# A change to a kernel

A Trainium2 kernel in Tile for eight cores. Each change is traced through the code before it is run; then its result is given, and at the end why.

## The inputs

From the reference program:

~~~python
kernel_name = 'mk_adaln_d1_jaxref_r8_9622e4'
~~~

The reference program's inputs, by name, type and shape, before any split over the cores:

~~~text
L0_attn_input: bfloat16 [8, 512, 128]
L0_attn_qkv: bfloat16 [128, 3, 16, 64]
L0_attn_q_bias: bfloat16 [16, 64]
L0_attn_positional: bfloat16 [32, 16, 64]
L0_attn_out_kernel: bfloat16 [1024, 128]
L0_attn_out_bias: bfloat16 [128]
L0_ffn_Wg: bfloat16 [128, 16]
L0_ffn_bg: bfloat16 [16]
L0_ffn_W1: bfloat16 [16, 128, 512]
L0_ffn_b1: bfloat16 [16, 512]
L0_ffn_W2: bfloat16 [16, 512, 128]
L0_ffn_b2: bfloat16 [16, 128]
L0_c: bfloat16 [8, 128]
L0_wmod: bfloat16 [128, 768]
~~~

## The kernel

This version passes the check below.

~~~python
import contextlib
import numpy as np
import ml_dtypes
import concourse.bass as bass
import concourse.tile as tile
from concourse import mybir
BF = mybir.dt.bfloat16
F16 = mybir.dt.float16
F32 = mybir.dt.float32
I32 = mybir.dt.int32
ALU = mybir.AluOpType
AF = mybir.ActivationFunctionType
AX = mybir.AxisListType
S, D, NH, HS, NF = 512, 128, 16, 64, 32
NE, HID, CAP = 16, 512, 256
NT = 4
SLOT = 32
NOV = 15
NSLOT = 1024
QS = float((3.0 * D * HS * NH) ** -0.25)
OS = float((NH * HS * D) ** -0.25)
KAPPA = float(np.sqrt(2.0) * NF ** -0.5 * HS ** -0.5)
MAGIC = 12582912.0
OFF = [0, 512, 896, 1152]
UNITS = [[0], [1], [2, 3]]
def input_shard_spec():
    b = ("core_a", "core_b", "hbm")
    return {"L0_attn_input": (b, None, None), "L0_c": (b, None)}
def _tables():
    pos = np.arange(S, dtype=np.float64)[:, None]
    idx = np.arange(NF)[None, :]
    ang = pos * 1250 ** (-(idx // 2 * 2) / NF)
    sn, cs = np.sin(ang).T, np.cos(ang).T
    even = (np.arange(NF) % 2 == 0)[:, None]
    key = np.where(even, sn, cs)
    t1 = np.where(even, -cs, cs) * (KAPPA * QS)
    t2 = sn * (KAPPA * QS)
    one = np.ones((64, S))
    ta = np.concatenate([one, t1, t2])
    tb = np.concatenate([t1, t2, one])
    swap = np.zeros((128, 32))
    swap[np.arange(32), np.arange(32) ^ 1] = 1
    small = np.concatenate([np.eye(128), swap, np.triu(np.ones((128, 128)), 1)], axis=1)
    bf = ml_dtypes.bfloat16
    return small.astype(bf), np.concatenate([ta, tb], axis=1).astype(bf), np.concatenate([key, key]).astype(bf)
def kernel(tc, ins, outs):
    nc = tc.nc
    V, A, G, T, SY = nc.vector, nc.scalar, nc.gpsimd, nc.tensor, nc.sync
    out = outs[0]
    pid = G.partition_id()
    tabs = _tables()
    smalld = nc.inline_tensor(tabs[0], name="tsmall")
    rotd = nc.inline_tensor(tabs[1], name="trot")
    keyd = nc.inline_tensor(tabs[2], name="tkey")
    with (
        tc.tile_pool(name="sb", bufs=1) as sb,
        tc.tile_pool(name="wk", bufs=2) as wk,
        contextlib.ExitStack() as stack,
    ):
        ps = stack.enter_context(tc.tile_pool(name="ps", bufs=1, space=bass.MemoryType.PSUM))
        def pS():
            return ps.tile([128, 2, 512], F32, name="pS", tag="S", bufs=2)
        def pO(shape=(128, 512), dt=F32):
            return ps.tile(list(shape), dt, name="pO", tag="O", bufs=2)
        def pT(dt=F32, n=512):
            return ps.tile([128, n], dt, name="pT", tag="T", bufs=2)
        def tl(shape, dt, name):
            return sb.tile(shape, dt, name=name)
        warm = tl([128, 512], BF, "warm")
        V.memset(warm[:], 1.0)
        ones = warm[:, 0:128]
        scr = tl([128, 1], F32, "scr")
        A.activation(scr[:], warm[:, 0:1], AF.Exp)
        x = tl([128, NT, D], BF, "x")
        SY.dma_start(out=x[:], in_=ins["L0_attn_input"][0].rearrange("(t p) d -> p t d", p=128))
        cT = tl([128, 1], BF, "cT")
        A.dma_start(out=cT[:], in_=ins["L0_c"][:, :].rearrange("o d -> d o"))
        tab = tl([128, 288], BF, "tab")
        SY.dma_start(out=tab[:], in_=smalld[:, :])
        wmod = tl([128, 768], BF, "wmod")
        A.dma_start(out=wmod[:], in_=ins["L0_wmod"][:, :])
        qkv = tl([128, 3, 1024], BF, "qkv")
        def ldqkv(i):
            SY.dma_start(out=qkv[:, i, :], in_=ins["L0_attn_qkv"][:, i].rearrange("d n h -> d (n h)"))
        ldqkv(0)
        posn = tl([32, 1024], BF, "posn")
        A.dma_start(out=posn[:], in_=ins["L0_attn_positional"][:, :, :].rearrange("f n h -> f (n h)"))
        qbr = tl([8, 128], BF, "qbr")
        A.dma_start(out=qbr[:], in_=ins["L0_attn_q_bias"][:, :].rearrange("(g a) h -> g (a h)", a=2))
        ldqkv(1)
        rot = tl([128, 2, 512], BF, "rot")
        SY.dma_start(out=rot[:].rearrange("p a b -> p (a b)"), in_=rotd[:, :])
        NK = 3
        KA = [tl([128, 512], BF, f"KA{s}") for s in range(NK)]
        KB = [tl([128, 512], BF, f"KB{s}") for s in range(NK)]
        for s in range(NK):
            SY.dma_start(out=KA[s][64:128, :], in_=keyd[:, :])
            SY.dma_start(out=KB[s][0:64, :], in_=keyd[:, :])
            if s == 0:
                ldqkv(2)
        xr = tl([128, NT, D], BF, "xr")
        SY.dma_start(out=xr[:], in_=ins["L0_attn_input"][0].rearrange("(p t) d -> p t d", t=NT))
        ob = tl([128, D], BF, "ob")
        SY.dma_start(out=ob[:], in_=ins["L0_attn_out_bias"][:].unsqueeze(0).to_broadcast([128, D]))
        wo = tl([128, 8, D], BF, "wo")
        SY.dma_start(out=wo[:], in_=ins["L0_attn_out_kernel"][:, :].rearrange("(g p) d -> p g d", p=128))
        wg = tl([128, NE], BF, "wg")
        SY.dma_start(out=wg[:], in_=ins["L0_ffn_Wg"][:, :])
        bg = tl([1, NE], BF, "bg")
        SY.dma_start(out=bg[:], in_=ins["L0_ffn_bg"][:].unsqueeze(0))
        b1 = tl([128, HID], BF, "b1")
        G.memset(b1[:], 0.0)
        for k in range(4):
            SY.dma_start(out=b1[32 * k:32 * k + NE, :], in_=ins["L0_ffn_b1"][:, :])
        b2 = tl([NE, D], BF, "b2")
        SY.dma_start(out=b2[:], in_=ins["L0_ffn_b2"][:, :])
        w1 = tl([128, NE, 512], BF, "w1")
        w2 = tl([128, NE, 4, D], BF, "w2")
        def ldw(i):
            e0 = (i % 4) * 4
            if i < 4:
                SY.dma_start(out=w1[:, e0:e0 + 4, :], in_=ins["L0_ffn_W1"][e0:e0 + 4].rearrange("e d h -> d e h"))
            else:
                SY.dma_start(out=w2[:, e0:e0 + 4].rearrange("p e a b -> p e (a b)"), in_=ins["L0_ffn_W2"][e0:e0 + 4].rearrange("e (p c) d -> p e (c d)", c=4))
        ident = tab[:, 0:128]
        swap = tab[:, 128:160]
        triS = tab[:, 160:288]
        V1 = tl([128, NT, NH, 65], BF, "V1")
        G.memset(V1[:, :, :, 64:65], 1.0)
        onesf = tl([128, 16], F32, "onesf")
        G.memset(onesf[:], 1.0)
        half = tl([128, NT], F32, "half")
        G.memset(half[:], -0.5)
        fb = tl([1, 1], F32, "fb")
        G.memset(fb[:], 255.5)
        ioi = tl([128, NSLOT], I32, "ioi")
        G.iota(ioi[:], pattern=[[1, NSLOT]], base=0, channel_multiplier=0)
        pidi = tl([128, 8], I32, "pidi")
        G.iota(pidi[:], pattern=[[128, 8]], base=0, channel_multiplier=1)
        def moments(src, nm):
            st = wk.tile([128, NT, 6], F32, name="st" + nm, tag="lnst")
            mv = wk.tile([128, NT, 2], F32, name="mv" + nm, tag="lnmv")
            for t in range(NT):
                V.bn_stats(st[:, t, :], src[:, t, :])
            for t in range(NT):
                V.bn_aggr(mv[:, t, :], st[:, t, :])
            rs = wk.tile([128, NT], F32, name="rs" + nm, tag="lnrs")
            ve = wk.tile([128, NT], F32, name="ve" + nm, tag="lnve")
            G.tensor_scalar(ve[:], mv[:, :, 1], 1e-5, None, op0=ALU.add)
            G.tensor_tensor(rs[:], ve[:], half[:], op=ALU.pow)
            return mv, rs
        ET = mybir.EngineType
        man = tc.manual_schedule(engines={ET.PE, ET.Activation, ET.DVE, ET.Pool})
        man.__enter__()
        pw0 = pS()
        for _ in range(7):
            T.matmul(pw0[:, 0, :], lhsT=ones, rhs=warm[:], start=True, stop=True)
        th = tl([128, 1], F32, "th")
        A.activation(th[:], cT[:], AF.Tanh, scale=0.5)
        xh = tl([128, NT, D], BF, "xh")
        mva, rsa = moments(x, "a")
        sl = tl([128, 1], F32, "sl")
        V.tensor_scalar(sl[:], th[:], 1.0, 0.5, op0=ALU.add, op1=ALU.mult)
        sil = tl([128, 1], BF, "sil")
        V.tensor_tensor(sil[:], sl[:], cT[:], op=ALU.mult)
        pm = pT()
        for k in range(6):
            T.matmul(pm[:, k:k + 1], lhsT=wmod[:, k * 128:(k + 1) * 128], rhs=sil[:], start=True, stop=True)
        modc = tl([128, 6], F32, "modc")
        V.tensor_copy(modc[:], pm[:, 0:6])
        ca1 = tl([128, 2], F32, "ca1")
        V.tensor_scalar(ca1[:, 0:1], modc[:, 1:2], 1.0, None, op0=ALU.add)
        V.tensor_scalar(ca1[:, 1:2], modc[:, 4:5], 1.0, None, op0=ALU.add)
        for t in range(NT):
            V.tensor_scalar(xh[:, t, :], x[:, t, :], mva[:, t, 0:1], rsa[:, t:t + 1], op0=ALU.subtract, op1=ALU.mult)
        WQ = tl([128, 8, 2, 128], BF, "WQ")
        wqv = qkv[:, 0, :].rearrange("p (g a c) -> p g a c", a=2, c=64)
        G.tensor_copy(WQ[:, :, 0, 0:64], wqv[:, :, 0, :])
        G.tensor_copy(WQ[:, :, 1, 64:128], wqv[:, :, 1, :])
        ptq = pO((128, 1024), BF)
        wqT = tl([128, 8, 128], BF, "wqT")
        for g in range(8):
            T.transpose(ptq[:, g * 128:(g + 1) * 128], qkv[:, 0, g * 128:(g + 1) * 128], ident)
        A.copy(wqT[:, 0:4, :].rearrange("p a b -> p (a b)"), ptq[:, 0:512])
        ptp = pO((128, 1024), BF)
        for g in range(8):
            T.transpose(ptp[:, g * 64:g * 64 + 32], posn[:, g * 128:(g + 1) * 128], ident[0:32, 0:32])
            T.transpose(ptp[:, g * 64 + 32:g * 64 + 64], posn[:, g * 128:(g + 1) * 128], swap[0:32, :])
        T.transpose(ptp[:, 512:520], qbr[:], ident[0:8, 0:8])
        posT = tl([128, 8, 64], BF, "posT")
        A.copy(posT[:].rearrange("p a b -> p (a b)"), ptp[:, 0:512])
        ptr = pT(BF, 512)
        for t in range(NT):
            T.transpose(ptr[:, t * 128:(t + 1) * 128], xh[:, t, :], ident)
        V.tensor_copy(wqT[:, 4:8, :].rearrange("p a b -> p (a b)"), ptq[:, 512:1024])
        hT = tl([128, S], BF, "hT")
        V.tensor_scalar(hT[:], ptr[:], ca1[:, 0:1], modc[:, 0:1], op0=ALU.mult, op1=ALU.add)
        qbc = tl([128, 8], BF, "qbc")
        V.tensor_copy(qbc[:], ptp[:, 512:520])
        pw = pS()
        for g in range(8):
            for ab in range(2):
                r = slice(ab * 64, ab * 64 + 64)
                T.matmul(pw[:, ab, g * 64:(g + 1) * 64], lhsT=wqT[r, g, :], rhs=posT[r, g, :], start=True, stop=True)
        A.copy(WQ[:, :, 0, 64:128], pw[:, 0, :].rearrange("p (g c) -> p g c", g=8))
        V.tensor_copy(WQ[:, :, 1, 0:64], pw[:, 1, :].rearrange("p (g c) -> p g c", g=8))
        bc = tl([128, 2, 8], F32, "bc")
        V.tensor_scalar(bc[0:64, 0, :], qbc[0:64, :], 1.0 / QS, None, op0=ALU.mult)
        V.tensor_scalar(bc[64:128, 1, :], qbc[64:128, :], 1.0 / QS, None, op0=ALU.mult)
        pcb = pO()
        for g in range(8):
            T.matmul(pcb[64:128, g:g + 1], lhsT=posT[0:64, g, :], rhs=qbc[0:64, g:g + 1], start=True, stop=True)
            T.matmul(pcb[0:64, 8 + g:9 + g], lhsT=posT[64:128, g, :], rhs=qbc[64:128, g:g + 1], start=True, stop=True)
        V.tensor_scalar(bc[64:128, 0, :], pcb[64:128, 0:8], 1.0 / QS, None, op0=ALU.mult)
        V.tensor_scalar(bc[0:64, 1, :], pcb[0:64, 8:16], 1.0 / QS, None, op0=ALU.mult)
        KSC = QS * QS / 8.0
        def proj_v(t, hf, eng):
            pv_ = pT()
            T.matmul(pv_[:], lhsT=hT[:, t * 128:(t + 1) * 128], rhs=qkv[:, 2, hf * 512:(hf + 1) * 512], start=True, stop=True)
            eng(V1[:, t, hf * 8:(hf + 1) * 8, 0:64], pv_[:].rearrange("p (n h) -> p n h", h=64))
        def proj_q1(g, ab):
            pq = pT()
            T.matmul(pq[:], lhsT=WQ[:, g, ab, :], rhs=hT[:], start=True, stop=True)
            q = wk.tile([128, S], BF, name=f"Q{ab}", tag=f"Q{ab}", bufs=2)
            V.scalar_tensor_tensor(q[:], pq[:], bc[:, ab, g:g + 1], rot[:, ab, :], op0=ALU.add, op1=ALU.mult)
            return q
        def proj_k(g, direct):
            s = g % NK
            pk = pT()
            T.matmul(pk[:], lhsT=qkv[:, 1, g * 128:(g + 1) * 128], rhs=hT[:], start=True, stop=True)
            if direct:
                A.mul(KA[s][0:64, :], pk[0:64, :], KSC)
                V.tensor_scalar(KB[s][64:128, :], pk[64:128, :], KSC, None, op0=ALU.mult)
            else:
                k2 = wk.tile([128, S], BF, name="k2", tag="k2", bufs=2)
                A.mul(k2[:], pk[:], KSC)
                SY.dma_start(out=KA[s][0:64, :], in_=k2[0:64, :])
                SY.dma_start(out=KB[s][64:128, :], in_=k2[64:128, :])
        oT = tl([128, 8, S], BF, "oT")
        rinv = tl([128, 8, NT, 2], F32, "rinv")
        def newPT():
            return wk.tile([128, 2, 1280], BF, name="PT", tag="PT", bufs=2)
        def score_unit(g, Q, PT, u, negm=None):
            K = (KA[g % NK], KB[g % NK])
            sp = pS()
            n = 0
            for j in u:
                w = S - 128 * j
                for ab in range(2):
                    T.matmul(sp[:, ab, n:n + w], lhsT=K[ab][:, j * 128:(j + 1) * 128], rhs=Q[ab][:, j * 128:S], start=True, stop=negm is None)
                    if negm is not None:
                        T.matmul(sp[:, ab, n:n + w], lhsT=ident[0:2, ab:ab + 1].to_broadcast([2, 128]), rhs=negm[:, j * 128:S], start=False, stop=True)
                n += w
            o0 = OFF[u[0]]
            A.activation(PT[:, :, o0:o0 + n], sp[:, :, 0:n], AF.Exp)
            for j in u:
                blk = PT[:, :, OFF[j]:OFF[j] + 128]
                G.affine_select(blk, blk, pattern=[[0, 2], [1, 128]], compare_op=ALU.is_ge, fill=0.0, base=0, channel_multiplier=-1)
        def newON():
            return wk.tile([128, NT, 128], BF, name="oN", tag="oN", bufs=2)
        def pv_half(g, PT, oN, b):
            o = pO((128, 2, 2, 65))
            for ii in range(2):
                i = 2 * b + ii
                for ab in range(2):
                    for j in range(i + 1):
                        c0 = OFF[j] + (i - j) * 128
                        T.matmul(o[:, ii, ab, :], lhsT=PT[:, ab, c0:c0 + 128], rhs=V1[:, j, 2 * g + ab, :], start=(j == 0), stop=(j == i))
            norm_half(rinv[:, g, 2 * b:2 * b + 2, :], o, oN, b)
        def norm_half(ri, o, oN, b):
            V.reciprocal(ri, o[:, :, :, 64])
            dst = oN[:, 2 * b:2 * b + 2, :].rearrange("p i (a h) -> p i a h", a=2)
            V.tensor_tensor(dst, o[:, :, :, 0:64], ri.unsqueeze(3).to_broadcast([128, 2, 2, 64]), op=ALU.mult)
        def transp(g, oN, engs):
            pt = pT(BF, 512)
            n = len(engs)
            for h in range(n):
                i0, i1 = h * NT // n, (h + 1) * NT // n
                for i in range(i0, i1):
                    T.transpose(pt[:, i * 128:(i + 1) * 128], oN[:, i, :], ident)
                dst = oT[:, g, i0 * 128:i1 * 128]
                engs[h](dst, pt[:, i0 * 128:i1 * 128])
        def gates_a():
            pg = pT()
            for i, k in enumerate((2, 5)):
                T.matmul(pg[:, i * 128:(i + 1) * 128], lhsT=sil[:].to_broadcast([128, 128]), rhs=wmod[:, k * 128:(k + 1) * 128], start=True, stop=True)
            A.copy(graw[:], pg[:, 0:256])
        graw = tl([128, 256], F32, "graw")
        gsg = tl([128, 256], F32, "gsg")
        gmag = tl([128, 256], F32, "gmag")
        gab = tl([128, 2, 128], F32, "gab")
        wos = tl([128, 8, D], BF, "wos")
        gas = tl([128, D], F32, "gas")
        gob = tl([128, D], F32, "gob")
        gobh = tl([128, D], BF, "gobh")
        gobl = tl([128, D], BF, "gobl")
        iof = tl([128, NSLOT], F16, "iof")
        io16 = tl([128, 16], F32, "io16")
        rev16 = tl([128, 16], F32, "rev16")
        e32 = tl([128, 16], F32, "e32")
        e32m = tl([128, 16], F32, "e32m")
        pidf = tl([128, 8], F32, "pidf")
        E = tl([128, NSLOT], BF, "E")
        lmask = tl([128, 16], F32, "lmask")
        identh = tl([128, 128], F16, "identh")
        ctx = tl([128, 16], F32, "ctx")
        sbc = tl([128, 1], BF, "sbc")
        cvec = tl([128, 16], F32, "cvec")
        pidm = tl([128, 1], F32, "pidm")
        rmask = tl([128, 8], F32, "rmask")
        pidmi = tl([128, 1], I32, "pidmi")
        gsteps = [
            lambda: G.tensor_scalar(gsg[:], graw[:], 0.0, 2.0, op0=ALU.is_ge, op1=ALU.mult),
            lambda: G.tensor_scalar(gsg[:], gsg[:], -1.0, None, op0=ALU.add),
            lambda: G.tensor_tensor(gmag[:], graw[:], gsg[:], op=ALU.mult),
            lambda: G.tensor_scalar(gmag[:], gmag[:], 0.25, None, op0=ALU.max),
            lambda: G.tensor_tensor(gab[:].rearrange("p a b -> p (a b)"), gmag[:], gsg[:], op=ALU.mult),
            lambda: G.tensor_scalar(gas[:], gab[:, 0, :], QS * OS, None, op0=ALU.mult),
            lambda: G.tensor_tensor(wos[:, 0:4], wo[:, 0:4], gas[:].unsqueeze(1).to_broadcast([128, 4, D]), op=ALU.mult),
            lambda: G.tensor_tensor(wos[:, 4:8], wo[:, 4:8], gas[:].unsqueeze(1).to_broadcast([128, 4, D]), op=ALU.mult),
            lambda: G.tensor_tensor(gob[:], gab[:, 0, :], ob[:], op=ALU.mult),
            lambda: G.tensor_copy(gobh[:], gob[:]),
            lambda: G.tensor_tensor(gobl[:], gob[:], gobh[:], op=ALU.subtract),
            lambda: G.tensor_copy(iof[:, 0:512], ioi[:, 0:512]),
            lambda: G.tensor_copy(iof[:, 512:1024], ioi[:, 512:1024]),
            lambda: G.tensor_copy(io16[:], ioi[:, 0:16]),
            lambda: G.tensor_scalar(rev16[:], io16[:], -1.0, 16.0, op0=ALU.mult, op1=ALU.add),
            lambda: G.tensor_scalar(e32[:], io16[:], 32.0, -1.0, op0=ALU.mult, op1=ALU.add),
            lambda: G.tensor_scalar(e32m[:], io16[:], 32.0, -480.0, op0=ALU.mult, op1=ALU.add),
            lambda: (G.tensor_copy(pidf[:], pidi[:]), V.tensor_scalar(pidmi[:], pidi[:, 0:1], 31, None, op0=ALU.bitwise_and), G.tensor_copy(pidm[:], pidmi[:])),
            lambda: G.tensor_scalar(E[:, 0:512].rearrange("p (a b) -> p a b", b=SLOT), io16[:].unsqueeze(2).to_broadcast([128, 16, SLOT]), pidm[:, 0:1], None, op0=ALU.is_equal),
            lambda: G.memset(lmask[:, 0:8], 1.0),
            lambda: G.memset(lmask[:, 8:16], 0.0),
            lambda: G.tensor_copy(rmask[:], lmask[:, bass.ds(8 - pid, 8)]),
            lambda: G.memset(ctx[:, 0:1], 0.0),
            lambda: G.tensor_copy(sbc[:], modc[:, 3:4]),
            lambda: G.tensor_copy(identh[:], ident),
        ]
        def gstep(n):
            for _ in range(n):
                if gsteps:
                    gsteps.pop(0)()
        proj_k(0, True)
        Qn = [proj_q1(0, 0), proj_q1(0, 1)]
        proj_k(1, False)
        PTs, oNs = {}, {}
        for g in range(8):
            Q = Qn
            Qn = [None, None]
            PTs[g] = newPT()
            score_unit(g, Q, PTs[g], UNITS[0])
            if g >= 2:
                transp(g - 2, oNs[g - 2], [V.tensor_copy])
            if g < 7:
                Qn[0] = proj_q1(g + 1, 0)
            if g >= 1:
                oNs[g - 1] = newON()
                pv_half(g - 1, PTs[g - 1], oNs[g - 1], 0)
            elif g == 0:
                proj_v(0, 0, V.tensor_copy)
            score_unit(g, Q, PTs[g], UNITS[1])
            if g < 7:
                Qn[1] = proj_q1(g + 1, 1)
            if g >= 1:
                pv_half(g - 1, PTs[g - 1], oNs[g - 1], 1)
            elif g == 0:
                proj_v(1, 0, A.copy)
            score_unit(g, Q, PTs[g], UNITS[2])
            if g < 6:
                proj_k(g + 2, False)
            if g == 0:
                proj_v(2, 0, V.tensor_copy)
                proj_v(3, 0, A.copy)
            if 1 <= g < 5:
                proj_v(g - 1, 1, A.copy if g % 2 == 0 else V.tensor_copy)
            if g == 1:
                gates_a()
            gstep(4 if g else 0)
            ldw(g)
        py = pT()
        pyf = py[:]
        def residual():
            T.matmul(pyf, lhsT=ident, rhs=xr[:].rearrange("p a b -> p (a b)"), start=True, stop=False, skip_group_check=True)
            for gg in (gobh, gobl):
                T.matmul(pyf.rearrange("p (a b) -> p a b", b=D), lhsT=ones[0:1, :], rhs=gg[0:1, :].unsqueeze(1).to_broadcast([1, NT, D]), start=False, stop=False, skip_group_check=True)
        def outproj(g):
            for t in range(NT):
                T.matmul(pyf[:, t * 128:(t + 1) * 128], lhsT=oT[:, g, :].rearrange("p (q t) -> p t q", t=NT)[:, t, :], rhs=wos[:, g, :], start=False, stop=(g == 7), skip_group_check=True)
        x1 = tl([128, NT, D], F32, "x1")
        xh2 = tl([128, NT, D], BF, "xh2")
        pyv = pyf.rearrange("p (a b) -> p a b", b=D)
        residual()
        transp(6, oNs[6], [V.tensor_copy])
        oNs[7] = newON()
        pv_half(7, PTs[7], oNs[7], 0)
        for g in range(4):
            outproj(g)
        pv_half(7, PTs[7], oNs[7], 1)
        for g in range(4, 6):
            outproj(g)
        transp(7, oNs[7], [A.copy, V.tensor_copy])
        ok1 = tl([128, 64], F32, "ok1")
        rv = rinv[:].rearrange("p a b c -> p (a b c)")
        G.tensor_scalar(ok1[:], rv, 1e-30, None, op0=ALU.is_ge)
        ok2 = tl([128, 64], F32, "ok2")
        G.tensor_scalar(ok2[:], rv, 1e25, None, op0=ALU.is_le)
        ok = tl([128, 64], BF, "ok")
        G.tensor_tensor(ok[:], ok1[:], ok2[:], op=ALU.mult)
        outproj(6)
        outproj(7)
        pf = pO()
        T.matmul(pf[0:1, 0:64], lhsT=ones[:, 0:1], rhs=ok[:], start=True, stop=True)
        bad64 = tl([1, 64], F32, "bad64")
        bad = tl([1, 1], I32, "bad")
        badf = tl([1, 1], F32, "badf")
        A.activation(bad64[:], pf[0:1, 0:64], AF.Relu, scale=-2.0, bias=fb[:], accum_out=badf[:])
        A.copy(bad[:], badf[:])
        xc = tl([128, NT, D], BF, "xc")
        nmr = tl([128, NT], F32, "nmr")
        def ln2():
            mv, rs = moments(pyv, "b")
            ng = wk.tile([128, NT], F32, name="ng", tag="ng", bufs=1)
            V.tensor_scalar(ng[:], mv[:, :, 0], -1.0, None, op0=ALU.mult)
            for t in range(2):
                V.tensor_scalar(xc[:, t, :], pyv[:, t, :], ng[:, t:t + 1], None, op0=ALU.add)
            for t in range(2, 4):
                A.activation(xc[:, t, :], pyv[:, t, :], AF.Identity, bias=ng[:, t:t + 1])
            G.tensor_copy(rs2[:], rs[:])
            G.tensor_tensor(nmr[:], ng[:], rs[:], op=ALU.mult)
        rs2 = tl([128, NT], F32, "rs2")
        ln2()
        man.__exit__(None, None, None)
        flag = nc.values_load(bad[0:1, 0:1], min_val=0, max_val=20000)
        with tc.If(flag > 0):
            negmask = tl([128, 128], BF, "negmask")
            G.memset(negmask[:], 0.0)
            G.affine_select(negmask[:], negmask[:], pattern=[[-1, 128]], compare_op=ALU.is_ge, fill=-1e30, base=0, channel_multiplier=1)
            residual()
            bcs = tl([128, 2], F32, "bcs")
            oTs = tl([128, S], BF, "oTs")
            mx8 = tl([128, NT, 2], BF, "mx8")
            negm = tl([2, S], BF, "negm")
            with tc.For_i(0, 8, 1) as g:
                K = (KA[0], KB[0])
                pk = pT()
                T.matmul(pk[:], lhsT=qkv[:, 1, bass.ds(g * 128, 128)], rhs=hT[:], start=True, stop=True)
                A.mul(KA[0][0:64, :], pk[0:64, :], KSC)
                V.tensor_scalar(KB[0][64:128, :], pk[64:128, :], KSC, None, op0=ALU.mult)
                V.tensor_copy(bcs[:], bc[:, :, bass.ds(g, 1)].rearrange("p a b -> p (a b)"))
                Q = []
                for ab in range(2):
                    pq = pT()
                    T.matmul(pq[:], lhsT=WQ[:, bass.ds(g, 1), ab, :].rearrange("p a b -> p (a b)"), rhs=hT[:], start=True, stop=True)
                    q = wk.tile([128, S], BF, name=f"Q{ab}", tag=f"Q{ab}", bufs=2)
                    V.scalar_tensor_tensor(q[:], pq[:], bcs[:, ab:ab + 1], rot[:, ab, :], op0=ALU.add, op1=ALU.mult)
                    Q.append(q)
                for i in range(NT):
                    sp = pS()
                    n = (i + 1) * 128
                    for ab in range(2):
                        T.matmul(sp[:, ab, 0:n], lhsT=Q[ab][:, i * 128:n], rhs=K[ab][:, 0:n], start=True, stop=False)
                        T.matmul(sp[:, ab, i * 128:n], lhsT=ident, rhs=negmask[:], start=False, stop=True)
                    V.tensor_reduce(mx8[:, i, :], sp[:, :, 0:n], axis=AX.X, op=ALU.max)
                pn = pO((128, 512), BF)
                for i in range(NT):
                    T.transpose(pn[0:2, i * 128:(i + 1) * 128], mx8[:, i, :], ident)
                V.tensor_scalar(negm[:], pn[0:2, :], -1.0, None, op0=ALU.mult)
                PT = newPT()
                for u in UNITS:
                    score_unit(0, Q, PT, u, negm)
                oN = newON()
                for b in range(2):
                    o = pO((128, 2, 2, 65))
                    for ii in range(2):
                        i = 2 * b + ii
                        for ab in range(2):
                            for j in range(i + 1):
                                c0 = OFF[j] + (i - j) * 128
                                T.matmul(o[:, ii, ab, :], lhsT=PT[:, ab, c0:c0 + 128], rhs=V1[:, j, bass.ds(g * 2 + ab, 1), :].rearrange("p a b -> p (a b)"), start=(j == 0), stop=(j == i))
                    norm_half(rinv[:, 0, 2 * b:2 * b + 2, :], o, oN, b)
                pt = pT(BF, 512)
                for i in range(NT):
                    T.transpose(pt[:, i * 128:(i + 1) * 128], oN[:, i, :], ident)
                V.tensor_copy(oTs[:], pt[:])
                for t in range(NT):
                    T.matmul(pyf[:, t * 128:(t + 1) * 128], lhsT=oTs[:].rearrange("p (q t) -> p t q", t=NT)[:, t, :], rhs=wos[:, bass.ds(g, 1), :].rearrange("p a b -> p (a b)"), start=False, stop=False, skip_group_check=True)
            ln2()
        man = tc.manual_schedule(engines={ET.PE, ET.Activation, ET.DVE, ET.Pool, ET.SP})
        man.__enter__()
        pcv = pO()
        T.matmul(pcv[:, 0:16], lhsT=sbc[:].to_broadcast([128, 128]), rhs=wg[:], start=True, stop=False)
        T.matmul(pcv[:, 0:16], lhsT=ones[0:1, :], rhs=bg[:], start=False, stop=True)
        A.copy(cvec[:], pcv[:, 0:16])
        ptr2 = pT(BF, 512)
        for t in range(NT):
            T.transpose(ptr2[:, t * 128:(t + 1) * 128], xc[:, t, :], ident)
        h2T = tl([128, S], BF, "h2T")
        V.tensor_scalar(h2T[:, 0:256], ptr2[:, 0:256], ca1[:, 1:2], None, op0=ALU.mult)
        A.activation(h2T[:, 256:512], ptr2[:, 256:512], AF.Identity, scale=ca1[:, 1:2])
        pl = pO()
        for t in range(NT):
            T.matmul(pl[:, t * 16:(t + 1) * 16], lhsT=h2T[:, t * 128:(t + 1) * 128], rhs=wg[:], start=True, stop=True)
        pwr = pS()
        for _ in range(5):
            T.matmul(pwr[:, 0, :], lhsT=ones, rhs=warm[:], start=True, stop=True)
        L = tl([128, NT, 16], F32, "L")
        for t in range(NT):
            V.scalar_tensor_tensor(L[:, t, :], pl[:, t * 16:(t + 1) * 16], rs2[:, t:t + 1], cvec[:], op0=ALU.mult, op1=ALU.add)
        for t in range(NT):
            A.activation(xh2[:, t, :], pyv[:, t, :], AF.Identity, bias=nmr[:, t:t + 1], scale=rs2[:, t:t + 1])
        mx = tl([128, NT], F32, "mx")
        V.tensor_reduce(mx[:], L[:], axis=AX.X, op=ALU.max)
        Dl = tl([128, NT, 16], F32, "Dl")
        V.tensor_tensor(Dl[:], L[:], mx[:].unsqueeze(2).to_broadcast([128, NT, 16]), op=ALU.subtract)
        tie = tl([128, NT, 16], F32, "tie")
        V.scalar_tensor_tensor(tie[:], Dl[:], 0.0, rev16[:].unsqueeze(1).to_broadcast([128, NT, 16]), op0=ALU.is_ge, op1=ALU.mult)
        Ex = tl([128, NT, 16], F32, "Ex")
        A.activation(Ex[:], Dl[:], AF.Exp)
        mt = tl([128, NT], F32, "mt")
        V.tensor_reduce(mt[:], tie[:], axis=AX.X, op=ALU.max)
        oh = tl([128, NT, 16], BF, "oh")
        V.tensor_tensor(oh[:], tie[:], mt[:].unsqueeze(2).to_broadcast([128, NT, 16]), op=ALU.is_equal)
        gs = tl([128, NT], F32, "gs")
        V.tensor_reduce(gs[:], Ex[:], axis=AX.X, op=ALU.add)
        gt = tl([128, NT], F32, "gt")
        V.reciprocal(gt[:], gs[:])
        A.copy(x1[:].rearrange("p a b -> p (a b)"), pyf)
        stack.close()
        pt8 = stack.enter_context(tc.tile_pool(name="pt8", bufs=1, space=bass.MemoryType.PSUM))
        def pB(k):
            return pt8.tile([128, 512], F32, name=f"pB{k}", tag=f"b{k}", bufs=1)
        def warmup(n, k):
            pwm = pB(k)
            for _ in range(n):
                T.matmul(pwm[:], lhsT=ones, rhs=warm[:], start=True, stop=True)
        pr = pB(1)
        pn_ = pB(2)
        for j in range(NT):
            T.matmul(pn_[:, 0:16], lhsT=ones, rhs=oh[:, j, :], start=(j == 0), stop=(j == NT - 1))
        for j in range(NT):
            T.matmul(pr[:, 0:64].rearrange("p (a b) -> p a b", b=16), lhsT=triS, rhs=oh[:, j, :].unsqueeze(1).to_broadcast([128, NT, 16]), start=(j == 0), stop=False, skip_group_check=True)
        for j in range(NT):
            T.matmul(pr[:, j * 16:64].rearrange("p (a b) -> p a b", b=16), lhsT=ident, rhs=oh[:, j, :].unsqueeze(1).to_broadcast([128, NT - j, 16]), start=False, stop=(j == NT - 1), skip_group_check=True)
        n1 = tl([128, 16], I32, "n1")
        V.tensor_scalar(n1[:], pn_[:, 0:16], 1.0, -1.0, op0=ALU.max, op1=ALU.add)
        te = tl([128, 16], I32, "te")
        V.tensor_scalar(te[:], n1[:], 5, None, op0=ALU.arith_shift_right)
        V.tensor_tensor_scan(ctx[:, 1:16], onesf[:, 0:15], te[:, 0:15], 0.0, op0=ALU.mult, op1=ALU.add)
        cnt = tl([128, 16], F32, "cnt")
        A.copy(cnt[:], pn_[:, 0:16])
        rk = tl([128, NT, 16], F32, "rk")
        prv = pr[:, 0:64].rearrange("p (a b) -> p a b", b=16)
        A.copy(rk[:], prv)
        d2 = tl([128, NT, 16], F32, "d2")
        V.tensor_tensor(d2[:], prv, e32[:].unsqueeze(1).to_broadcast([128, NT, 16]), op=ALU.add)
        ba = tl([128, 16], F32, "ba")
        V.scalar_tensor_tensor(ba[:], ctx[:], float(SLOT), e32m[:], op0=ALU.mult, op1=ALU.subtract)
        cmp = tl([128, 16, 15], F32, "cmp")
        V.tensor_tensor(cmp[:], ctx[:, 1:16].unsqueeze(1).to_broadcast([128, 16, 15]), io16[:].unsqueeze(2).to_broadcast([128, 16, 15]), op=ALU.is_le)
        d1 = tl([128, NT, 16], F32, "d1")
        V.scalar_tensor_tensor(d1[:], prv, 32.5, ba[:].unsqueeze(1).to_broadcast([128, NT, 16]), op0=ALU.is_gt, op1=ALU.mult)
        tef = tl([128, 16], I32, "tef")
        with nc.allow_low_precision(reason="integer counts"):
            V.tensor_reduce(tef[:], cmp[:], axis=AX.X, op=ALU.add)
        V.tensor_tensor(d1[:], d1[:], d2[:], op=ALU.add)
        V.tensor_tensor(d1[:], d1[:], oh[:], op=ALU.mult)
        dest = tl([128, NT], F32, "dest")
        V.tensor_reduce(dest[:], d1[:], axis=AX.X, op=ALU.add)
        wov1 = tl([128, NOV, 512], BF, "wov1")
        wov2 = tl([128, NOV, 4, D], BF, "wov2")
        def dyn(eng, u0, u1):
            regs = [eng.alloc_register(f"te{i}") for i in range(u0, u1)]
            eng.load(regs, tef[0:1, u0:u1])
            return [eng.snap(r, min_val=0, max_val=NE - 1) for r in regs]
        def cp1(fn, v, u):
            fn(wov1[:, u, :], w1[:, bass.ds(v, 1), :].rearrange("p a b -> p (a b)"))
        def cp2(fn, v, u):
            fn(wov2[:, u].rearrange("p a b -> p (a b)"), w2[:, bass.ds(v, 1)].rearrange("p e a b -> p (e a b)"))
        every = tl([128, 8, 16], F32, "every")
        sps = list(range(0, 8))
        evs = dyn(SY, 0, 15)
        for u in sps:
            SY.dma_start(out=wov1[:, u, :], in_=ins["L0_ffn_W1"][bass.ds(evs[u], 1)].rearrange("e d h -> d (e h)"))
        for u in range(8):
            SY.dma_start(out=wov2[:, u].rearrange("p a b -> p (a b)"), in_=ins["L0_ffn_W2"][bass.ds(evs[u], 1)].rearrange("e (p c) d -> p (e c d)", c=4))
        eva = dyn(A, 8, 12)
        cp1(A.copy, eva[0], 8)
        desth = tl([128, NT], F16, "desth")
        G.tensor_copy(desth[:], dest[:])
        sel = tl([128, 2, NT, 512], BF, "sel")
        for hf in range(2):
            for t in range(NT):
                V.tensor_scalar(sel[:, hf, t, :], iof[:, hf * 512:(hf + 1) * 512], dest[:, t:t + 1], None, op0=ALU.is_equal)
            if hf == 1:
                V.tensor_scalar(E[:, 512:1024].rearrange("p (a b) -> p a b", b=SLOT), tef[:].unsqueeze(2).to_broadcast([128, 16, SLOT]), pidm[:, 0:1], None, op0=ALU.is_equal)
        evg = dyn(G, 11, 15)
        tcc = tc.collective(replica_groups=[list(range(8))], shared_outs=[every[:]], sems=1)
        cc = tcc.__enter__()
        cc.remote_dma_broadcast_einops(every[:], cnt[:], remote_sem=cc.sems[0], repeat="R p f -> S p R f")
        for u in range(11, 15):
            cp1(G.tensor_copy, evg[u - 11], u)
        xs = tl([128, NSLOT], BF, "xs")
        hh = tl([128, 4, NSLOT], BF, "hh")
        y = tl([128, 8, D], BF, "y")
        gbb = gab[:, 1, :].unsqueeze(1).to_broadcast([128, 4, D])
        def ebc(hf, n0, n1):
            return E[0:16, hf * 512 + n0 * SLOT:hf * 512 + n1 * SLOT]
        def hcs(ap, hc):
            return ap.rearrange("p (q c) -> p c q", c=4)[:, hc, :]
        def b1mm(dst, hf):
            for hc in range(4):
                r = slice(32 * hc, 32 * hc + 32)
                T.matmul(dst[hc], lhsT=hcs(b1[r, :], hc), rhs=E[r, hf * 512:(hf + 1) * 512], start=True, stop=False, skip_group_check=True)
        def relu(k, dst, src):
            if k:
                A.activation(dst, src, AF.Relu)
            else:
                V.tensor_scalar(dst, src, 0.0, None, op0=ALU.max)
        def sort(hf):
            px = pB(4 + hf)
            for t in range(NT):
                T.matmul(px[:], lhsT=xh2[:, t, :], rhs=sel[:, hf, t, :], start=(t == 0), stop=(t == NT - 1))
            A.activation(xs[:, hf * 512:(hf + 1) * 512], px[:], AF.Identity, bias=modc[:, 3:4], scale=ca1[:, 1:2])
        def ffn2(hf, ks):
            n = 4 // len(ks)
            p = [pB(k) for k in ks]
            for s in range(4):
                s_ = s % n
                T.matmul(p[s // n][:, s_ * 128:(s_ + 1) * 128], lhsT=ebc(hf, 4 * s, 4 * s + 4), rhs=b2[:], start=(s_ == 0), stop=False, skip_group_check=True)
            for hc in range(4):
                for s in range(4):
                    s_ = s % n
                    for c in range(4):
                        u = 4 * s + c
                        if hf and u >= NOV:
                            continue
                        w = (wov2 if hf else w2)[:, u, hc, :]
                        c0 = hf * 512 + u * SLOT
                        T.matmul(p[s // n][c * 32:(c + 1) * 32, s_ * 128:(s_ + 1) * 128], lhsT=hh[:, hc, c0:c0 + SLOT], rhs=w, start=False, stop=(hc == 3), skip_group_check=True, tile_position=(0, c * 32))
            for k in range(len(ks)):
                V.tensor_tensor(y[:, hf * 4 + k * n:hf * 4 + k * n + n, :], p[k][:, 0:n * 128].rearrange("p (a b) -> p a b", b=128), gbb[:, 0:n], op=ALU.mult)
        P2 = tl([128, 8, S], BF, "P2")
        db = tl([128, S], F16, "db")
        def p2(s):
            V.tensor_scalar(P2[:, s, :], db[:], pidf[:, s:s + 1], None, op0=ALU.is_equal)
        bank = [pB(k)[:] for k in range(4)]
        warmup(4, 7)
        b1mm(bank, 0)
        pdb = pB(6)
        for t in range(NT):
            T.matmul(pdb[:, t * 128:(t + 1) * 128], lhsT=desth[:, t:t + 1].to_broadcast([128, 128]), rhs=identh[:], start=True, stop=True)
        A.copy(db[:], pdb[:])
        sort(0)
        sort(1)
        cp1(A.copy, eva[1], 9)
        cp1(A.copy, eva[2], 10)
        for s in range(4):
            p2(s)
        for hc in range(4):
            for u in range(16):
                T.matmul(bank[hc][:, u * SLOT:(u + 1) * SLOT], lhsT=hcs(w1[:, u, :], hc), rhs=xs[:, u * SLOT:(u + 1) * SLOT], start=False, stop=True, skip_group_check=True)
            relu(hc % 2, hh[:, hc, 0:512], bank[hc])
        bankd = [pB(k)[:] for k in range(4, 8)]
        b1mm(bankd, 1)
        evv = dyn(V, 8, 15)
        for u in range(8, 12):
            cp2(V.tensor_copy, evv[u - 8], u)
        for u in range(12, 15):
            cp2(G.tensor_copy, evg[u - 11], u)
        cc.wait_inc(cc.sems[0], 16, acquire=[every[:]])
        tcc.__exit__(None, None, None)
        ffn2(0, [1])
        for hc in range(4):
            for u in range(NOV):
                T.matmul(bankd[hc][:, u * SLOT:(u + 1) * SLOT], lhsT=hcs(wov1[:, u, :], hc), rhs=xs[:, 512 + u * SLOT:512 + (u + 1) * SLOT], start=False, stop=True, skip_group_check=True)
            relu(hc % 2, hh[:, hc, 512:512 + NOV * SLOT], bankd[hc][:, 0:NOV * SLOT])
        pz = [pB(2), pB(3)]
        def unsort(hf, i):
            for s in range(4 * hf, 4 * hf + 4):
                T.matmul(pz[i // 2][:, (i % 2) * 128:(i % 2 + 1) * 128], lhsT=P2[:, s, i * 128:(i + 1) * 128], rhs=y[:, s, :], start=(i % 2 == 0 and s == 0), stop=(s == 7), skip_group_check=True)
        em = tl([128, 8, 16], F32, "em")
        base = tl([128, 16], F32, "base")
        gp = tl([128, NT, 16], F32, "gp")
        gpos = tl([128, NT], F32, "gpos")
        gk = tl([128, NT], F32, "gk")
        V.tensor_tensor(em[:], every[:], rmask[:].unsqueeze(2).to_broadcast([128, 8, 16]), op=ALU.mult)
        p2(4)
        V.tensor_reduce(base[:], em[:].rearrange("p r e -> p e r"), axis=AX.X, op=ALU.add)
        p2(5)
        V.tensor_tensor(gp[:], rk[:], base[:].unsqueeze(1).to_broadcast([128, NT, 16]), op=ALU.add)
        p2(6)
        V.tensor_tensor(gp[:], gp[:], oh[:], op=ALU.mult)
        p2(7)
        V.tensor_reduce(gpos[:], gp[:], axis=AX.X, op=ALU.add)
        V.scalar_tensor_tensor(gk[:], gpos[:], float(CAP), gt[:], op0=ALU.is_le, op1=ALU.mult)
        unsort(0, 0)
        unsort(0, 1)
        ffn2(1, [0, 1])
        unsort(0, 2)
        unsort(0, 3)
        fin = [tl([128, 2, D], BF, f"fin{k}") for k in range(2)]
        for k in range(2):
            unsort(1, 2 * k)
            unsort(1, 2 * k + 1)
            for i in range(2 * k, 2 * k + 2):
                V.scalar_tensor_tensor(fin[k][:, i % 2, :], pz[k][:, (i % 2) * 128:(i % 2 + 1) * 128], gk[:, i:i + 1], x1[:, i, :], op0=ALU.mult, op1=ALU.add)
        man.__exit__(None, None, None)
        allx = [tl([128, 8, 2, D], BF, f"allx{k}") for k in range(2)]
        with tc.collective(replica_groups=[list(range(8))], shared_outs=[allx[0][:], allx[1][:]], sems=2) as cc:
            for k in range(2):
                cc.remote_dma_broadcast_einops(allx[k][:].rearrange("p r t d -> p r (t d)"), fin[k][:].rearrange("p t d -> p (t d)"), remote_sem=cc.sems[k], repeat="R p f -> S p R f")
            for k in range(2):
                cc.wait_inc(cc.sems[k], 16, acquire=[allx[k][:]])
                SY.dma_start(out=out[:, :, :].rearrange("b (p k t) d -> k p b t d", k=2, t=2)[k], in_=allx[k][:])
~~~

## The check

Each version is built for the chip and then run in the instruction-level simulator with its race detector on. The run must end, and the outputs must be finite and agree with the reference within bounds. A version can fail by a data race, a semaphore race, a deadlock, NaN or inf, wrong values, a read of memory that it has not written, or a refusal by the build. The simulator fills memory that was never written with NaN and refuses most reads of bytes that still belong to an earlier tile. Tile gives a tile its slot at its first write; tiles of one tag take their slots in the order in which the code first writes them, while other ready work may be reordered; a deadlock over slots is found when the kernel is built. The race detector takes semaphore waits and drains, with what follows from them, as order. Queue order serves between TensorE's matmuls and transposes, except in the row-tile case below; on another engine it does not order a compute instruction's write after an earlier compute instruction's read, whatever the distance. It also counts as data races, when nothing orders them, two engines on one PSUM bank and 32-partition quadrant, reads included; two matmuls from different row tiles of one tiling mode into one bank and quadrant; and two Pool instructions in which different Q7 cores both read or both write the same 16 partitions, the cores being counted from each operand's start partition. A wait on an engine's compute instruction covers its earlier compute instructions. Most reads of SBUF or PSUM bytes last written under another tensor's name are refused, padding included.

## Change 1, to the kernel above

~~~diff
--- before.py
+++ after.py
@@ -61,9 +61,9 @@
         def pS():
             return ps.tile([128, 2, 512], F32, name="pS", tag="S", bufs=2)
         def pO(shape=(128, 512), dt=F32):
-            return ps.tile(list(shape), dt, name="pO", tag="O", bufs=2)
+            return ps.tile(list(shape), dt, name="pO", tag="O", bufs=1)
         def pT(dt=F32, n=512):
-            return ps.tile([128, n], dt, name="pT", tag="T", bufs=2)
+            return ps.tile([128, n], dt, name="pT", tag="T", bufs=3)
         def tl(shape, dt, name):
             return sb.tile(shape, dt, name=name)
         warm = tl([128, 512], BF, "warm")
@@ -146,8 +146,7 @@
                 V.bn_aggr(mv[:, t, :], st[:, t, :])
             rs = wk.tile([128, NT], F32, name="rs" + nm, tag="lnrs")
             ve = wk.tile([128, NT], F32, name="ve" + nm, tag="lnve")
-            G.tensor_scalar(ve[:], mv[:, :, 1], 1e-5, None, op0=ALU.add)
-            G.tensor_tensor(rs[:], ve[:], half[:], op=ALU.pow)
+            G.tensor_scalar(rs[:], mv[:, :, 1], 1e-5, -0.5, op0=ALU.add, op1=ALU.pow)
             return mv, rs
         ET = mybir.EngineType
         man = tc.manual_schedule(engines={ET.PE, ET.Activation, ET.DVE, ET.Pool})
@@ -173,37 +172,38 @@
         V.tensor_scalar(ca1[:, 1:2], modc[:, 4:5], 1.0, None, op0=ALU.add)
         for t in range(NT):
             V.tensor_scalar(xh[:, t, :], x[:, t, :], mva[:, t, 0:1], rsa[:, t:t + 1], op0=ALU.subtract, op1=ALU.mult)
-        WQ = tl([128, 8, 2, 128], BF, "WQ")
+        WQ = [tl([128, 8, 128], BF, f"WQ{ab}") for ab in range(2)]
         wqv = qkv[:, 0, :].rearrange("p (g a c) -> p g a c", a=2, c=64)
-        G.tensor_copy(WQ[:, :, 0, 0:64], wqv[:, :, 0, :])
-        G.tensor_copy(WQ[:, :, 1, 64:128], wqv[:, :, 1, :])
+        G.tensor_copy(WQ[0][:, :, 0:64], wqv[:, :, 0, :])
+        G.tensor_copy(WQ[1][:, :, 64:128], wqv[:, :, 1, :])
         ptq = pO((128, 1024), BF)
         wqT = tl([128, 8, 128], BF, "wqT")
         for g in range(8):
             T.transpose(ptq[:, g * 128:(g + 1) * 128], qkv[:, 0, g * 128:(g + 1) * 128], ident)
         A.copy(wqT[:, 0:4, :].rearrange("p a b -> p (a b)"), ptq[:, 0:512])
-        ptp = pO((128, 1024), BF)
+        ptp = pT(BF, 512)
         for g in range(8):
             T.transpose(ptp[:, g * 64:g * 64 + 32], posn[:, g * 128:(g + 1) * 128], ident[0:32, 0:32])
             T.transpose(ptp[:, g * 64 + 32:g * 64 + 64], posn[:, g * 128:(g + 1) * 128], swap[0:32, :])
-        T.transpose(ptp[:, 512:520], qbr[:], ident[0:8, 0:8])
         posT = tl([128, 8, 64], BF, "posT")
-        A.copy(posT[:].rearrange("p a b -> p (a b)"), ptp[:, 0:512])
+        A.copy(posT[:].rearrange("p a b -> p (a b)"), ptp[:])
         ptr = pT(BF, 512)
         for t in range(NT):
             T.transpose(ptr[:, t * 128:(t + 1) * 128], xh[:, t, :], ident)
         V.tensor_copy(wqT[:, 4:8, :].rearrange("p a b -> p (a b)"), ptq[:, 512:1024])
         hT = tl([128, S], BF, "hT")
         V.tensor_scalar(hT[:], ptr[:], ca1[:, 0:1], modc[:, 0:1], op0=ALU.mult, op1=ALU.add)
+        pw = [pS(), pS()]
+        for ab in range(2):
+            r = slice(ab * 64, ab * 64 + 64)
+            for g in range(8):
+                T.matmul(pw[ab][:, 0, g * 64:(g + 1) * 64], lhsT=wqT[r, g, :], rhs=posT[r, g, :], start=True, stop=True)
+        A.copy(WQ[0][:, :, 64:128], pw[0][:, 0, :].rearrange("p (g c) -> p g c", g=8))
+        V.tensor_copy(WQ[1][:, :, 0:64], pw[1][:, 0, :].rearrange("p (g c) -> p g c", g=8))
+        pqb = pT(BF, 512)
+        T.transpose(pqb[:, 0:8], qbr[:], ident[0:8, 0:8])
         qbc = tl([128, 8], BF, "qbc")
-        V.tensor_copy(qbc[:], ptp[:, 512:520])
-        pw = pS()
-        for g in range(8):
-            for ab in range(2):
-                r = slice(ab * 64, ab * 64 + 64)
-                T.matmul(pw[:, ab, g * 64:(g + 1) * 64], lhsT=wqT[r, g, :], rhs=posT[r, g, :], start=True, stop=True)
-        A.copy(WQ[:, :, 0, 64:128], pw[:, 0, :].rearrange("p (g c) -> p g c", g=8))
-        V.tensor_copy(WQ[:, :, 1, 0:64], pw[:, 1, :].rearrange("p (g c) -> p g c", g=8))
+        V.tensor_copy(qbc[:], pqb[:, 0:8])
         bc = tl([128, 2, 8], F32, "bc")
         V.tensor_scalar(bc[0:64, 0, :], qbc[0:64, :], 1.0 / QS, None, op0=ALU.mult)
         V.tensor_scalar(bc[64:128, 1, :], qbc[64:128, :], 1.0 / QS, None, op0=ALU.mult)
@@ -220,7 +220,7 @@
             eng(V1[:, t, hf * 8:(hf + 1) * 8, 0:64], pv_[:].rearrange("p (n h) -> p n h", h=64))
         def proj_q1(g, ab):
             pq = pT()
-            T.matmul(pq[:], lhsT=WQ[:, g, ab, :], rhs=hT[:], start=True, stop=True)
+            T.matmul(pq[:], lhsT=WQ[ab][:, g, :], rhs=hT[:], start=True, stop=True)
             q = wk.tile([128, S], BF, name=f"Q{ab}", tag=f"Q{ab}", bufs=2)
             V.scalar_tensor_tensor(q[:], pq[:], bc[:, ab, g:g + 1], rot[:, ab, :], op0=ALU.add, op1=ALU.mult)
             return q
@@ -230,7 +230,7 @@
             T.matmul(pk[:], lhsT=qkv[:, 1, g * 128:(g + 1) * 128], rhs=hT[:], start=True, stop=True)
             if direct:
                 A.mul(KA[s][0:64, :], pk[0:64, :], KSC)
-                V.tensor_scalar(KB[s][64:128, :], pk[64:128, :], KSC, None, op0=ALU.mult)
+                A.mul(KB[s][64:128, :], pk[64:128, :], KSC)
             else:
                 k2 = wk.tile([128, S], BF, name="k2", tag="k2", bufs=2)
                 A.mul(k2[:], pk[:], KSC)
@@ -450,7 +450,7 @@
                 Q = []
                 for ab in range(2):
                     pq = pT()
-                    T.matmul(pq[:], lhsT=WQ[:, bass.ds(g, 1), ab, :].rearrange("p a b -> p (a b)"), rhs=hT[:], start=True, stop=True)
+                    T.matmul(pq[:], lhsT=WQ[ab][:, bass.ds(g, 1), :].rearrange("p a b -> p (a b)"), rhs=hT[:], start=True, stop=True)
                     q = wk.tile([128, S], BF, name=f"Q{ab}", tag=f"Q{ab}", bufs=2)
                     V.scalar_tensor_tensor(q[:], pq[:], bcs[:, ab:ab + 1], rot[:, ab, :], op0=ALU.add, op1=ALU.mult)
                     Q.append(q)
~~~

### Trace

1. Hunks, in order.
 - `pO` goes from bufs=2 to bufs=1 and `pT` from bufs=2 to bufs=3 (PSUM tags O and T).
 - `moments`: two Pool instructions become one `G.tensor_scalar` with add then pow. `ve` is left without an access.
 - `WQ` [128,8,2,128] becomes two tiles [128,8,128], `WQ0` and `WQ1`.
 - `ptp` moves from tag O to T, 512 bf16 columns. The `qbr` transpose moves to a new T tile `pqb`.
 - `pw` becomes two `pS()` tiles, loop order ab then g. The `qbc` copy moves after the `WQ` evacuations.
 - `proj_q1` and the fallback loop index `WQ[ab]`.
 - Direct `proj_k`: the `KB` write moves from Vector to Scalar.

2. PSUM space. Tag S is [128,2,512] fp32, 4096 bytes, two banks, times 2 = 4 banks. O's largest tile is 2048 bytes, one bank, times 1. T's largest is 512 fp32, one bank, times 3. The sum is 4+1+3 = 8 banks, the 8 that the Trainium skill's PSUM page gives per partition. Before it was 4+2+2 = 8. It fits exactly, and PSUM tiles are padded to whole banks, so no fraction is hidden.

3. Does one O slot make a cycle? That needs a tile first written before its predecessor's last reader in the order of the engines.
 - `ptq`'s last reader is `V.tensor_copy(wqT[:, 4:8, :]...)`. The next O tile is `pcb`, whose first matmul comes after it. With `ptp` still in O the span would have overlapped; it is now in T.
 - `pcb` is read by two `V.tensor_scalar` into `bc`. The next O tile is `o` in `pv_half(0, ..., 0)` at g=1, much later.
 - Middle trip g=4: `pv_half(3,...,0)` writes `o` and Vector runs `norm_half`; then `pv_half(3,...,1)` waits for that. Nothing ahead of `norm_half` on Vector needs the second `o`.
 - Tail: `pf` is read by the Scalar Relu; then `pcv`, read by `A.copy(cvec...)`; then `pl`, whose inputs `h2T` come after that copy on Scalar.
 - Fallback loop: `pn`, `o`, `o`, each read before the next is written.
 Every span ends before the next begins, so O costs stalls only.

4. T with three slots. First writes run `pm`, `ptp`, `ptr`, `pqb`, then `pk`, `pq`, `pq`. `pqb` is the fourth and takes `pm`'s slot, freed by `V.tensor_copy(modc[:], pm[:, 0:6])`, early on Vector. `pk` needs the `ptp` slot, freed by `A.copy(posT...)`. Late, `py` holds one slot until `A.copy(x1...)`, leaving two for `transp(6)`, `transp(7)`, the fallback's `pk`, `pq`, `pq`, `pt`, and `ptr2`. Formerly one was left. No wait here points forward.

5. S slots. `pw0` takes one, `pw[0]` the other, and `pw[1]` the slot of `pw0`, which has no reader beyond TensorE. The first score tile waits for `A.copy(WQ[0]...)`, the second for the Vector copy into `WQ[1]`. Both precede any score matmul.

6. Row tiles in `pw`: `r` is rows 0–63 for ab=0 and 64–127 for ab=1, two row tiles that must not share a bank and quadrant. Each writes `pw[ab][:, 0, ...]`, and these are two different live tiles, so two banks. `pw0` used the full array, hence not another row tile of the same mode. The Scalar read is of `pw[0]` and the Vector read of `pw[1]`: different banks, no collision. In `pcb` the row tiles write partitions 64–127 and 0–63, different quadrants, as printed.

7. Does the reorder deadlock Vector against TensorE? Vector runs wqT copy, hT, WQ[1] copy, qbc, bc. TensorE runs ptr transposes, pw matmuls, pqb transpose, pcb. `pw` needs `wqT` (Vector's earlier copy) and `posT` (Scalar). `qbc` needs `pqb`, which follows `pw` on TensorE; `pcb` needs `qbc`. The chain alternates forward with no back edge.

8. Bytes of `ptp` and `pqb`. For g=0 the columns are 0–63, for g=3 192–255, for g=7 448–511; so `A.copy(..., ptp[:])` over 512 columns reads only written data. `pqb[:, 0:8]` is written by the [8,128] transpose into 128 partitions by 8 columns, and exactly those 8 are read. Eight is even and starts word-aligned, so the pairwise 2-byte transpose write lands properly.

9. `WQ` coverage. `WQ[0]` columns 0–63 come from Pool and 64–127 from Scalar; `WQ[1]` 64–127 from Pool and 0–63 from Vector. `WQ[ab][:, g, :]` is [128,128], all written, the same values as the old `[:, g, ab, :]`. In the fallback, `bass.ds(g, 1)` then `"p a b -> p (a b)"` gives [128,128] too. SBUF bytes are the same: 2×2048 against 4096.

10. The fused Pool instruction computes (var + 1e-5) ** -0.5, the value of the old pair with `half` = -0.5. Operands are SBUF: `mv` comes from `V.bn_aggr`, [128,4] with step 2, all written. Is pow allowed as op1 of a Pool tensor_scalar? The passing lines use pow on Pool through tensor_tensor and two-op tensor_scalar on Pool (`op0=ALU.is_ge, op1=ALU.mult`). The Trainium skill does not say whether pow is excluded in this form, so this stays a residual risk of refusal. Partitions start at 0 on both sides, so each Q7 core stays on its own sixteen. `ve` is never written, so it never takes a slot, and no line reads it.

11. Direct `proj_k`: two Scalar instructions read halves of one `pk` bank on one engine, so no two engines meet there. The output `KB[0][64:128]` is disjoint from the key table's `KB[s][0:64]`. Shape [64,512], bf16 out of fp32 PSUM, and `KSC` unchanged. Removing the Vector reader only drops a wait.

12. Weighing. The tightest new accesses are the single O slot and the row-tile writes of `pw`; `ptp = pT(BF, 512)` closes the first and `pw = [pS(), pS()]` the second. What remains open is acceptance of pow as the second operation of the Pool instruction. The forecast is that the version passes, with a refusal by the build as the main alternative.

Verdict before the run: it passes the check (chance of passing: 80 in 100).

### Result

The version was refused by the build.

~~~text
AssertionError: tensor_scalar on nc.gpsimd: op0=add and op1=pow must each be one of bypass, add, subtract, mult, max, min, is_equal, is_gt, is_ge, is_le, is_lt, the Pool engine's TENSOR_SCALAR op set (neuron-cc: NCC_IXCG966 "Instruction engine check failed (Pool)"; a bit-vector op pair is a Vector-engine-only form there, NCC_IBIR766). not_equal and the bit-vector ops run on nc.vector.tensor_scalar; divide, pow, mod and abs_max on neither engine's tensor_scalar
~~~

## Trying a fix

Steps 10 and 12 of the trace already name this risk. The message confirms it: in the new `G.tensor_scalar(rs[:], mv[:, :, 1], 1e-5, -0.5, op0=ALU.add, op1=ALU.pow)`, `op1=pow` lies outside the Pool engine's TENSOR_SCALAR op set. The earlier pair took pow through `tensor_tensor`, which the build accepts.

~~~diff
--- before.py
+++ after.py
@@ -147,5 +147,6 @@
             rs = wk.tile([128, NT], F32, name="rs" + nm, tag="lnrs")
             ve = wk.tile([128, NT], F32, name="ve" + nm, tag="lnve")
-            G.tensor_scalar(rs[:], mv[:, :, 1], 1e-5, -0.5, op0=ALU.add, op1=ALU.pow)
+            G.tensor_scalar(ve[:], mv[:, :, 1], 1e-5, None, op0=ALU.add)
+            G.tensor_tensor(rs[:], ve[:], half[:], op=ALU.pow)
             return mv, rs
         ET = mybir.EngineType
~~~

The two restored Pool instructions stood in the passing kernel, and `ve` and `half` are still declared, so this refusal ends; no other printed `tensor_scalar` uses pow. The refusal may have hidden a later fault: PSUM is exactly full at 4+1+3 banks, and one O slot must serve `ptq`, `pcb`, each `o` and the tail without a cycle. The two `pw` tiles keep the row tiles in separate banks. A pass is likely. Chance of passing: 85 in 100.

The patched version passed the check.

The run confirms that restoring the add and the `tensor_tensor` pow removes the refusal and that the rest of the change passes with it; the patched version was not run on a chip. The patch cures the fault and adds no order beyond the passing kernel's. It gives up one part of the change, the single fused Pool instruction in `moments`. No run tested any other hunk alone, so none is proven by itself.

## Why change 1 failed

The rule comes from the message: both operations of a `tensor_scalar` must be in the engine's set for that instruction, and `pow` is accepted on neither engine's `tensor_scalar`, so moving the fused line to Vector would not have helped. Before the change `pow` stood in a different instruction, with the exponent held in the tensor `half`, and the `tensor_scalar` beside it carried `add` alone.

The trace in hindsight. Step 10 reached the deciding place and asked the right question, "Is pow allowed as op1 of a Pool tensor_scalar?", then left it as "a residual risk of refusal". It joined two separate facts, `pow` through `tensor_tensor` and two-operation `tensor_scalar` with other operations, and let them stand for a form that neither shows.

The printed kernel held a hint: every `G.tensor_scalar` in it uses only `add`, `mult`, `max` or a comparison, and the sole `pow` goes through a tensor filled by `G.memset(half[:], -0.5)`. A constant exponent kept in a [128, 4] tile suggests that the scalar form was unavailable. That is a hint, not proof; the list itself is printed in the message.

The bank sum in step 2 recounts correctly (4+1+3 = 8). The refusal says nothing of the slot arguments in steps 3 to 5 and 7 or of the row-tile argument in step 6, and the patched version, which keeps those hunks, passed. One detail of step 3 is wrong: only `h2T[:, 256:512]` is written on Scalar after the `cvec` copy, while `h2T[:, 0:256]` is written on Vector. The conclusion stands, since the copy that frees the slot for `pl` reads only `pcv`, which TensorE writes earlier.

To carry over. When a change puts a new operation into either place of a `tensor_scalar`, as by fusing a `tensor_tensor` into it, check that operation against the set allowed for `tensor_scalar` on that engine: `pow` passes in Pool's `tensor_tensor` and is refused in `tensor_scalar` on Pool and Vector alike.
